# Half-width level products in alternating halves of the PP accumulator in `mix_and_route`, with the matching reads in `take` and the PE waits in `level`

A Trainium2 kernel in raw Bass, reviewed for correctness before it was run.

## The reference

~~~python
import numpy as np
import jax
import jax.numpy as jnp
def _softmax(x, axis=-1):
    return jax.nn.softmax(x, axis=axis)
def _gelu(x):
    return jax.nn.gelu(x, approximate=True)
def _silu(x):
    return jax.nn.silu(x)
def _sigmoid(x):
    return jax.nn.sigmoid(x)
def _layernorm(x, axis=-1, eps=1e-05):
    m = jnp.mean(x, axis=axis, keepdims=True)
    v = jnp.var(x, axis=axis, keepdims=True)
    return (x - m) / jnp.sqrt(v + eps)
def _scatter_add(tgt, idx, src, axis=0):
    return tgt.at[idx].add(src)
def _segment_sum(src, seg, n):
    return jax.ops.segment_sum(src, seg, n)
kernel_name = 'mk_macaron_d1_jaxref_r4_4d12ae'
def setup_inputs(seed: int=0):
    np.random.seed(seed)
    _w = jnp.asarray
    def _L0_attn_setup():
        import jax, jax.numpy as jnp
        from jax import lax
        import numpy as np
        HEAD_SIZE = 64
        D_MIX = 32
        D_DECAY = 64
        D_GATE = 64
        def _wkv6(r, k, v, w, u):
            B, T, C = r.shape
            N = HEAD_SIZE
            H = C // N
            to_h = lambda a: a.reshape(B, T, H, N).transpose(1, 0, 2, 3)
            rT, kT, vT, wT = map(to_h, (r, k, v, w))
            def step(S, inp):
                rt, kt, vt, wt = inp
                kv = kt[..., :, None] * vt[..., None, :]
                y = jnp.einsum('bhi,bhij->bhj', rt, S + u[None, :, :, None] * kv)
                S = wt[..., None] * S + kv
                return (S, y)
            S0 = jnp.zeros((B, H, N, N), r.dtype)
            _, y = lax.scan(step, S0, (rT, kT, vT, wT))
            return y.transpose(1, 0, 2, 3).reshape(B, T, C)
        key = jax.random.key(seed)
        B, T, C = (4, 512, 256)
        H = C // HEAD_SIZE
        ks = jax.random.split(key, 24)
        n = lambda i, shape, s=1.0: jax.random.normal(ks[i], shape, dtype=jnp.float32) * s
        return {'x': n(0, (B, T, C)), 'maa_x': n(1, (C,), 0.1), 'maa_w': n(2, (C,), 0.1), 'maa_k': n(3, (C,), 0.1), 'maa_v': n(4, (C,), 0.1), 'maa_r': n(5, (C,), 0.1), 'maa_g': n(6, (C,), 0.1), 'maa_w1': n(7, (C, 5 * D_MIX), 0.01), 'maa_w2': n(8, (5, D_MIX, C), 0.01), 'Wr': n(9, (C, C), C ** (-0.5)), 'Wk': n(10, (C, C), C ** (-0.5)), 'Wv': n(11, (C, C), C ** (-0.5)), 'Wo': n(12, (C, C), C ** (-0.5)), 'gate_w1': n(13, (C, D_GATE), 0.01), 'gate_w2': n(14, (D_GATE, C), 0.01), 'time_decay': n(15, (C,), 1.0) - 4.0, 'decay_w1': n(16, (C, D_DECAY), 0.01), 'decay_w2': n(17, (D_DECAY, C), 0.01), 'u': n(18, (H, HEAD_SIZE), 0.1), 'ln_g': jnp.ones((C,), jnp.float32), 'ln_b': jnp.zeros((C,), jnp.float32)}
    _L0_attn_in = _L0_attn_setup()
    def _L0_ffn_setup():
        import math
        import jax, jax.numpy as jnp
        import numpy as np
        NUM_EXPERTS = 16
        TOP_K = 2
        CAPACITY_FACTOR = 1.25
        key = jax.random.key(seed)
        k1, k2, k3, k4 = jax.random.split(key, 4)
        d, dff, E = (256, 1024, NUM_EXPERTS)
        x = jax.random.normal(k1, (4, 512, d), dtype=jnp.float32)
        router_w = jax.random.normal(k2, (E, d), dtype=jnp.float32) * d ** (-0.5)
        router_b = jnp.zeros((E,), dtype=jnp.float32)
        w1 = jax.random.normal(k3, (E, d, dff), dtype=jnp.float32) * 0.02
        b1 = jnp.zeros((E, dff), dtype=jnp.float32)
        w2 = jax.random.normal(k4, (E, dff, d), dtype=jnp.float32) * 0.02
        b2 = jnp.zeros((E, d), dtype=jnp.float32)
        return {'x': x, 'router_w': router_w, 'router_b': router_b, 'w1': w1, 'b1': b1, 'w2': w2, 'b2': b2}
    _L0_ffn_in = _L0_ffn_setup()
    _d = {'L0_attn_x': _L0_attn_in['x'], 'L0_attn_maa_x': _L0_attn_in['maa_x'], 'L0_attn_maa_w': _L0_attn_in['maa_w'], 'L0_attn_maa_k': _L0_attn_in['maa_k'], 'L0_attn_maa_v': _L0_attn_in['maa_v'], 'L0_attn_maa_r': _L0_attn_in['maa_r'], 'L0_attn_maa_g': _L0_attn_in['maa_g'], 'L0_attn_maa_w1': _L0_attn_in['maa_w1'], 'L0_attn_maa_w2': _L0_attn_in['maa_w2'], 'L0_attn_Wr': _L0_attn_in['Wr'], 'L0_attn_Wk': _L0_attn_in['Wk'], 'L0_attn_Wv': _L0_attn_in['Wv'], 'L0_attn_Wo': _L0_attn_in['Wo'], 'L0_attn_gate_w1': _L0_attn_in['gate_w1'], 'L0_attn_gate_w2': _L0_attn_in['gate_w2'], 'L0_attn_time_decay': _L0_attn_in['time_decay'], 'L0_attn_decay_w1': _L0_attn_in['decay_w1'], 'L0_attn_decay_w2': _L0_attn_in['decay_w2'], 'L0_attn_u': _L0_attn_in['u'], 'L0_attn_ln_g': _L0_attn_in['ln_g'], 'L0_attn_ln_b': _L0_attn_in['ln_b'], 'L0_ffn_router_w': _L0_ffn_in['router_w'], 'L0_ffn_router_b': _L0_ffn_in['router_b'], 'L0_ffn_w1': _L0_ffn_in['w1'], 'L0_ffn_b1': _L0_ffn_in['b1'], 'L0_ffn_w2': _L0_ffn_in['w2'], 'L0_ffn_b2': _L0_ffn_in['b2']}
    _x0 = _d['L0_attn_x']
    _d['L0_attn_x'] = jax.random.normal(jax.random.fold_in(jax.random.key(seed), 1), (8, 1024, 256), dtype=_x0.dtype)
    del _x0
    return _d
def reference(L0_attn_x, L0_attn_maa_x, L0_attn_maa_w, L0_attn_maa_k, L0_attn_maa_v, L0_attn_maa_r, L0_attn_maa_g, L0_attn_maa_w1, L0_attn_maa_w2, L0_attn_Wr, L0_attn_Wk, L0_attn_Wv, L0_attn_Wo, L0_attn_gate_w1, L0_attn_gate_w2, L0_attn_time_decay, L0_attn_decay_w1, L0_attn_decay_w2, L0_attn_u, L0_attn_ln_g, L0_attn_ln_b, L0_ffn_router_w, L0_ffn_router_b, L0_ffn_w1, L0_ffn_b1, L0_ffn_w2, L0_ffn_b2):
    def _L0_attn_ref(x, maa_x, maa_w, maa_k, maa_v, maa_r, maa_g, maa_w1, maa_w2, Wr, Wk, Wv, Wo, gate_w1, gate_w2, time_decay, decay_w1, decay_w2, u, ln_g, ln_b):
        import jax, jax.numpy as jnp
        from jax import lax
        import numpy as np
        HEAD_SIZE = 64
        D_MIX = 32
        D_DECAY = 64
        D_GATE = 64
        def _wkv6(r, k, v, w, u):
            B, T, C = r.shape
            N = HEAD_SIZE
            H = C // N
            to_h = lambda a: a.reshape(B, T, H, N).transpose(1, 0, 2, 3)
            rT, kT, vT, wT = map(to_h, (r, k, v, w))
            def step(S, inp):
                rt, kt, vt, wt = inp
                kv = kt[..., :, None] * vt[..., None, :]
                y = jnp.einsum('bhi,bhij->bhj', rt, S + u[None, :, :, None] * kv)
                S = wt[..., None] * S + kv
                return (S, y)
            S0 = jnp.zeros((B, H, N, N), r.dtype)
            _, y = lax.scan(step, S0, (rT, kT, vT, wT))
            return y.transpose(1, 0, 2, 3).reshape(B, T, C)
        B, T, C = x.shape
        H, N = (C // HEAD_SIZE, HEAD_SIZE)
        xx = jnp.concatenate([jnp.zeros_like(x[:, :1]), x[:, :-1]], axis=1) - x
        xxx = x + xx * maa_x
        lora = jnp.tanh(xxx @ maa_w1).reshape(B, T, 5, D_MIX)
        m = jnp.einsum('btfd,fdc->fbtc', lora, maa_w2)
        mw, mk, mv, mr, mg = (m[0], m[1], m[2], m[3], m[4])
        xw = x + xx * (maa_w + mw)
        xk = x + xx * (maa_k + mk)
        xv = x + xx * (maa_v + mv)
        xr = x + xx * (maa_r + mr)
        xg = x + xx * (maa_g + mg)
        r = xr @ Wr
        k = xk @ Wk
        v = xv @ Wv
        g = jnp.tanh(xg @ gate_w1) @ gate_w2
        w = time_decay + jnp.tanh(xw @ decay_w1) @ decay_w2
        wdec = jnp.exp(-jnp.exp(w))
        y = _wkv6(r, k, v, wdec, u)
        yh = y.reshape(B, T, H, N)
        mu = yh.mean(-1, keepdims=True)
        var = yh.var(-1, keepdims=True)
        yn = ((yh - mu) / jnp.sqrt(var + 0.00064)).reshape(B, T, C) * ln_g + ln_b
        return yn * g @ Wo
    def _L0_ffn_ref(x, router_w, router_b, w1, b1, w2, b2):
        import math
        import jax, jax.numpy as jnp
        import numpy as np
        NUM_EXPERTS = 16
        TOP_K = 2
        CAPACITY_FACTOR = 1.25
        E, k = (NUM_EXPERTS, TOP_K)
        B, S, d = x.shape
        tokens = B * S
        capacity = max(1, int(math.ceil(CAPACITY_FACTOR * tokens * k / E)))
        x2d = x.reshape(tokens, d)
        logits = x2d @ router_w.T + router_b
        vals, idx = jax.lax.top_k(logits, k)
        gates = jax.nn.softmax(vals, axis=-1)
        flat_e = idx.reshape(-1)
        oh = (flat_e[:, None] == jnp.arange(E)[None, :]).astype(jnp.int32)
        pos = jnp.take_along_axis(jnp.cumsum(oh, axis=0) - 1, flat_e[:, None], axis=1)[:, 0]
        kept = pos < capacity
        kept2 = kept.reshape(tokens, k)
        denom = jnp.sum(gates * kept2, axis=-1, keepdims=True)
        gates = jnp.where(kept2, gates / (denom + 1e-09), 0.0)
        slot = flat_e * capacity + pos
        slot_safe = jnp.where(kept, slot, E * capacity)
        x_rep = jnp.repeat(x2d, k, axis=0)
        buf = jnp.zeros((E * capacity + 1, d), x.dtype).at[slot_safe].set(x_rep)
        packed = buf[:E * capacity].reshape(E, capacity, d)
        h = jax.nn.gelu(jnp.einsum('ecd,edf->ecf', packed, w1) + b1[:, None, :], approximate=False)
        expert_out = jnp.einsum('ecf,efd->ecd', h, w2) + b2[:, None, :]
        eflat = expert_out.reshape(E * capacity, d)
        gathered = eflat[jnp.clip(slot, 0, E * capacity - 1)]
        w = (gates.reshape(-1) * kept.astype(x.dtype))[:, None]
        out = (gathered * w).reshape(tokens, k, d).sum(axis=1)
        return out.reshape(B, S, d)
    x = L0_attn_x
    x = x + 0.5 * _L0_ffn_ref(_layernorm(x, axis=-1), L0_ffn_router_w, L0_ffn_router_b, L0_ffn_w1, L0_ffn_b1, L0_ffn_w2, L0_ffn_b2)
    x = x + _L0_attn_ref(_layernorm(x, axis=-1), L0_attn_maa_x, L0_attn_maa_w, L0_attn_maa_k, L0_attn_maa_v, L0_attn_maa_r, L0_attn_maa_g, L0_attn_maa_w1, L0_attn_maa_w2, L0_attn_Wr, L0_attn_Wk, L0_attn_Wv, L0_attn_Wo, L0_attn_gate_w1, L0_attn_gate_w2, L0_attn_time_decay, L0_attn_decay_w1, L0_attn_decay_w2, L0_attn_u, L0_attn_ln_g, L0_attn_ln_b)
    x = x + 0.5 * _L0_ffn_ref(_layernorm(x, axis=-1), L0_ffn_router_w, L0_ffn_router_b, L0_ffn_w1, L0_ffn_b1, L0_ffn_w2, L0_ffn_b2)
    return x
_drawn_inputs = setup_inputs
def setup_inputs(seed=0):
    import zlib
    import numpy as np
    out = dict(_drawn_inputs(seed))
    spreads = {'L0_attn_ln_g': (1.0, 0.6),
     'L0_attn_ln_b': (0.0, 0.8),
     'L0_ffn_router_b': (0.0, 0.281),
     'L0_ffn_b1': (0.0, 0.296),
     'L0_ffn_b2': (0.0, 0.1)}
    factors = {'L0_attn_maa_x': 8.0,
     'L0_attn_maa_w': 200.0,
     'L0_attn_maa_k': 8.0,
     'L0_attn_maa_v': 8.0,
     'L0_attn_maa_r': 8.0,
     'L0_attn_maa_g': 8.0,
     'L0_attn_maa_w1': 8.0,
     'L0_attn_maa_w2': 8.0,
     'L0_attn_Wr': 3.97,
     'L0_attn_Wk': 3.971,
     'L0_attn_Wv': 3.966,
     'L0_attn_Wo': 3.96,
     'L0_attn_gate_w1': 3.972,
     'L0_attn_gate_w2': 3.993,
     'L0_attn_time_decay': 200.0,
     'L0_attn_decay_w1': 200.0,
     'L0_attn_decay_w2': 200.0,
     'L0_attn_u': 8.0}
    for name, (base, spread) in spreads.items():
        noise = np.random.default_rng([zlib.crc32(name.encode()), seed]).standard_normal(out[name].shape)
        drawn = base * np.exp(spread * noise) if base else spread * noise
        out[name] = jnp.asarray(drawn.astype(out[name].dtype))
    for name, factor in factors.items():
        out[name] = (out[name] * factor).astype(out[name].dtype)
    return out
~~~

## The kernel before

This version passed the check below.

Parts that the change does not touch are left out, as marked.

~~~python
import concourse.bass as bass
from concourse import mybir
from contextlib import ExitStack
F32 = mybir.dt.float32
F32R = mybir.dt.float32r
U32 = mybir.dt.uint32
ALU = mybir.AluOpType
ACT = mybir.ActivationFunctionType
AX = mybir.AxisListType
P = 128
T = 8192
SEQ = 1024
D = 256
DC = D // P
E = 16
TOPK = 2
CAP = 1280
DFF = 1024
FC = DFF // P
NT = T // P
GQ = 4
NG = NT // GQ
GT = GQ * P
BS = 256
NB = CAP // BS
H = 4
N = 64
LEVELS = 7
SKIP = 1 << 20
SLABS = CAP // P
# ... lines 31 to 47 left out
class Chain:
    def __init__(self, eng, sem, base=0):
        self.eng, self.sem, self.base, self.n = eng, sem, base, 0
    def __call__(self, ins):
        ins.then_inc(self.sem, 1)
        self.n += 1
    def settle(self):
        self.eng.wait_ge(self.sem, self.base + self.n)
def constants(nc, S):
    done, made, zeroed = S.sem("const_loaded"), S.sem("const_made"), S.sem("const_zeroed")
    numbered = S.sem("const_numbered")
    with nc.Block() as block:
# ... lines 60 to 74 left out
        def _(pool):
# ... lines 76 to 90 left out
            c.settle()
def root(act, S, var, eps, out, at):
    act.wait_ge(S.var_ready, at)
    act.activation(out, var, ACT.Sqrt, bias=eps).then_inc(S.rstd_ready, 1)
def route(nc, S, tag):
    with ExitStack() as ctx:
        def sb(name, shape, dt=F32):
            return ctx.enter_context(nc.sbuf_tensor(f"{tag}r_{name}", shape, dt))
        def ps(name, shape):
            return ctx.enter_context(nc.psum_tensor(f"{tag}r_{name}", shape, F32))
        def sem(name):
            return S.sem(f"{tag}_{name}")
        RING = 4
        XRING = 8
# ... lines 105 to 151 left out
        STEPS = range(-3, NG)
        with nc.Block() as block:
# ... lines 154 to 301 left out
            def _(pe):
                def prefix(g):
# ... lines 304 to 310 left out
                    pe.matmul(pC[u][:, :, :], S.ones[:, :], seen[u][:, :].unsqueeze(1).to_broadcast([P, GQ, E]),
                              start=False, stop=True).then_inc(prefix_ready, 1)
                def turn(g):
                    u = g % 2
# ... lines 315 to 383 left out
def experts(nc, S, tag):
    with ExitStack() as ctx:
        def sb(name, shape, dt=F32):
            return ctx.enter_context(nc.sbuf_tensor(f"{tag}e_{name}", shape, dt))
        def ps(name, shape):
            return ctx.enter_context(nc.psum_tensor(f"{tag}e_{name}", shape, F32))
        def sem(name):
            return S.sem(f"{tag}_{name}")
        HI, LO = 0, 1
        SIZES = (512, 512, 256)
        BLOCKS = len(SIZES)
        CH = BLOCKS * FC
        UNITS = CAP // BS
        NCH, NU = 2 * CH, 2 * UNITS
        LAG = 2
        SLOTS = 4
        FULL = SIZES[0]
# ... lines 401 to 453 left out
        with nc.Block() as block:
# ... lines 455 to 587 left out
            def _(pool):
# ... lines 589 to 592 left out
                def send(i, u, m):
# ... lines 594 to 604 left out
                    for q in range(2):
                        pool.indirect_dma_start(
                            S.acc[tag][:, :], bass.IndirectOffsetOnAxis(ap=to[m][:, q:q + 1], axis=0),
                            ob[m][:, q, :], None, bounds_check=T + CAP - 1, compute_op=ALU.add).then_inc(stored[m], 16)
                for k in range(4):
                    weights_high(0, 0, k)
                def step(i, first, last):
                    for u in range(2):
                        i1, u1 = (i, 1) if u == 0 else (i + 1, 0)
                        more = not (last and u == 1)
                        if not (first and u == 0):
                            send(i if u else i - 1, 1 - u, UNITS - 1)
                        if more:
                            if due(i * NCH + u * CH):
# ... lines 619 to 634 left out
            def _(dve):
# ... lines 636 to 639 left out
                def split_x(i, u, m):
                    n = u * UNITS + m
                    b = m // 2
                    r = (u * BLOCKS + b) % 2
                    ts = slice(m % 2 * BS, m % 2 * BS + BS)
                    dve.wait_ge(turned, i * NU + n + 1)
                    if m % 2 == 0 and due(i * NCH + (u * BLOCKS + b - 1) * FC):
                        dve.wait_ge(up_full, i * NCH + (u * BLOCKS + b - 1) * FC)
                    dve.tensor_copy(xT[r][HI][:, :, ts], pT[n % 2][:, :, :]).then_inc(xT_high, 1)
                    dve.wait_ge(xT_high, i * NU + n + 1)
                    dve.tensor_tensor(xT[r][LO][:, :, ts], pT[n % 2][:, :, :], xT[r][HI][:, :, ts],
                                      ALU.subtract).then_inc(xT_ready, 1)
                    if due(n + i * NU - UNITS + 1):
                        dve.wait_ge(stored[m], i * 64 + u * 32)
                    dve.scalar_tensor_tensor(out=gate[m][:, :], in0=xp[m][:, :, FIRST],
                                             scalar=S.iota_f[:, bass.ds(i * 2 + u, 1)], in1=xp[m][:, :, GATE01],
                                             op0=ALU.is_equal, op1=ALU.mult).then_inc(gate_part, 1)
                    dve.tensor_copy(to[m][:, :], xp[m][:, :, TOKEN].bitcast(U32))
                    dve.wait_ge(gate_part, i * NU + n + 1)
                    dve.tensor_tensor(gate[m][:, :], gate[m][:, :], xp[m][:, :, GATE1], ALU.add).then_inc(xp_free, 1)
# ... lines 660 to 665 left out
                def out(i, u, m):
                    n = i * NU + (u * UNITS + m)
                    b = m // 2
                    if m == units(b)[-1]:
                        dve.wait_ge(chunk_down, i * NCH + (u * BLOCKS + b + 1) * FC)
                    else:
                        dve.wait_ge(half_full, i * 4 + (2 * u + b + 1))
                    if due(n - UNITS + 1):
                        dve.wait_ge(stored[m], i * 64 + u * 32)
                    if m == 0:
                        dve.wait_ge(b2_loaded[u], i * 16 + 16)
                    banks = slice(2 * (m % 2), 2 * (m % 2) + 2)
                    dve.tensor_tensor(ob[m][:, :, :], pO[:, banks, D:2 * D],
                                      b2[u][:, :].unsqueeze(1).to_broadcast([P, 2, D]), ALU.add).then_inc(out_part, 1)
                    dve.wait_ge(out_part, n + 1)
                    dve.tensor_tensor(ob[m][:, :, :], pO[:, banks, 0:D], ob[m][:, :, :],
                                      ALU.add).then_inc(out_ready, 1)
                for k in range(2):
                    weights_low(0, 0, k)
                for m in units(0):
                    split_x(0, 0, m)
                for k in range(2, 4):
                    weights_low(0, 0, k)
                def step(i, first, last):
                    for c in range(NCH):
                        u, b, f = place(c)
                        if f == 1 and not (first and c < FC):
                            u0, b0, _ = place(c - FC)
                            for m in units(b0):
                                out(i if c >= FC else i - 1, u0, m)
                        split_h(i, c)
                        u1, b1, over = after(u, b)
                        if f in (3, 5) and not (over and last):
                            j = f // 2 - 1
                            if j < len(units(b1)):
                                split_x(i + 1 if over else i, u1, units(b1)[j])
                        if b < 2 and f in (4, 7) and not (last and u == 1):
                            weights_low(i if u == 0 else i + 1, 1 - u, 2 * b + f // 7)
                    if last:
                        for m in units(BLOCKS - 1):
                            out(i, 1, m)
                loop_with_ends(dve, E // 2, step)
def finish(nc, S):
    written = S.sem("written")
    with nc.Block() as block:
        @block.sync
        def _(sp):
            parts = 8
            n = T // parts
            for j in range(parts):
                sp.dma_start(S.out[j * n:(j + 1) * n, :], S.acc["b"][j * n:(j + 1) * n, :]).then_inc(written, 16)
            sp.wait_ge(written, parts * 16)
def mix_and_route(nc, S):
    with ExitStack() as ctx:
        def sb(name, shape, dt=F32):
            return ctx.enter_context(nc.sbuf_tensor(f"m_{name}", shape, dt))
        def sem(name):
            return S.sem(f"m_{name}")
        XIN, XOUT, RING = 4, 3, 3
        xin = [sb(f"xin{u}", [P, GQ, D]) for u in range(XIN)]
        xout = [sb(f"xout{u}", [P, GQ, D]) for u in range(XOUT)]
        st = sb("st", [P, GQ, 6])
        mv = sb("mv", [P, GQ, 2])
        rstd = [sb(f"rstd{u}", [P, GQ]) for u in range(2)]
        shift = [sb(f"shift{u}", [P, GQ]) for u in range(2)]
        xT = [sb(f"xT{u}", [P, DC, GT + 1]) for u in range(2)]
        xx = sb("xx", [P, DC, GT])
        xxx = sb("xxx", [P, DC, GT])
        lora = sb("lora", [P, GT])
        lorag = sb("lorag", [N, GT // 2])
        TMP = 3
        tmp = [sb(f"tmp{j}", [P, GT]) for j in range(TMP)]
        xf = [sb(f"xf{f}", [P, DC, GT]) for f in range(5)]
        twg = [sb(f"twg{u}", [P, GT]) for u in range(2)]
        wl = sb("wl", [P, DC * GT])
        W = sb("W", [P, DC * GT])
        part_of = [W] + [sb(f"tot{l}", [P, DC * GT >> l]) for l in range(1, LEVELS)]
        whole = [sb(f"whole{u}", [P, DC * GQ]) for u in range(2)]
        RP = [sb(f"RP{u}", [P, DC, GT]) for u in range(2)]
        KS = [sb(f"KS{u}", [P, DC, GT]) for u in range(2)]
        RU = sb("RU", [P, DC, GT])
        V = [sb(f"V{u}", [P, GQ, D]) for u in range(2)]
        G = [sb(f"G{u}", [P, GQ, D]) for u in range(2)]
        A = sb("A", [P, 2 * 2 * GQ, N])
        Af = sb("Af", [P, 2 * 2 * GQ, P])
        KR = sb("KR", [P, GQ, D])
        xn = KR
        St = sb("St", [P, 2 * GQ, 2, N])
        Y = sb("Y", [P, GQ, D])
        Y2 = sb("Y2", [P, GQ, D])
        Gb = KR
        ygT = sb("ygT", [P, DC, GT])
        var = sb("var", [P, GQ * H])
        mvar = sb("mvar", [P, GQ * H])
        minus_half = sb("minus_half", [P, GQ * H])
        rvar = sb("rvar", [P, GQ * H])
        row = [sb(f"row{u}", [P, GQ, ROW]) for u in range(RING)]
        sidx = [sb(f"sidx{u}", [P, GQ, TOPK], U32) for u in range(RING)]
        xTr = ygT
        rst = sb("rst", [P, GQ, 6])
        rmv = sb("rmv", [P, GQ, 2])
        rrstd = sb("rrstd", [P, GQ])
# ... lines 768 to 797 left out
        PP = ctx.enter_context(nc.psum_tensor("m_PP", [P, 2, GT], F32))
        PT = ctx.enter_context(nc.psum_tensor("m_PT", [P, 2, GT], F32))
        NBK = 4
        B = [ctx.enter_context(nc.psum_tensor(f"m_B{k}", [P, GT], F32)) for k in range(NBK)]
        ch_d, maa_w1_d, maa_w2_d, square, gw1_d, gw2_d, dw1_d, dw2_d, ln_g_d, ln_b_d = S.mix_weights
        strip = lambda w, f: w[:, :, 32 * f:32 * f + 32]
        STRIPS = [0, 4, 1, 2]
        REST = 3
# ... lines 806 to 824 left out
        rate_ready, w_ready, tot_done, rp_done, ks_done = (
            sem(n) for n in ("rate_ready", "w_ready", "tot_done", "rp_done", "ks_done"))
        prod_ready, prod_used, af_ready, av_done = (sem(n) for n in ("prod_ready", "prod_used", "af_ready", "av_done"))
        state_done, y_ready, gates_ready, yg_ready, yr_ready = (
            sem(n) for n in ("state_done", "y_ready", "gates_ready", "yg_ready", "yr_ready"))
# ... lines 830 to 840 left out
        STEPS = range(-2, NG + 3)
        live = lambda g: 0 <= g < NG
        tiles = lambda g: slice(g * GQ, (g + 1) * GQ)
        KRT, IN, ROUTE, YG = "KRT", "IN", "ROUTE", "YG"
        turns, fills, roots, turn_of = {}, {}, {}, [0] * NBK
# ... lines 846 to 875 left out
        def drained(eng, name, g):
            if live(g):
                k, n = fills[name, g]
                eng.wait_ge(free[k], n + 1)
        def drains(ins, name, g):
            ins.then_inc(free[fills[name, g][0]], 1)
        def turned(eng, name, g):
            if live(g):
# ... lines 884 to 889 left out
        def chunks(g):
            return GQ if g % 2 == 0 else GQ - 1
        def mix_of(m):
            return (STRIPS[m // 4 * 2 + m % 2], m // 2 % 2) if m < 8 else (REST, m - 8)
        last_use = {0: "DW", 4: "GW", 1: "K1", 2: "V1", 3: "R1"}
        mixes = {f: 1 + max(m for m in range(10) if mix_of(m)[0] == f) for f in range(5)}
# ... lines 896 to 899 left out
        def pieces(l):
            return (part_of[l] if l < LEVELS else None)[:, :].rearrange("p (b h) -> p b h", h=2)
        with nc.Block() as block:
            @block.sync
# ... lines 904 to 923 left out
            def _(dve):
# ... lines 925 to 956 left out
                def centre_wv():
# ... lines 958 to 962 left out
                    c.settle()
                    dve.tensor_tensor(by_head, by_head, wv_mean[:, :].unsqueeze(2).to_broadcast([P, DC * H, N]),
                                      ALU.subtract).then_inc(wv_centred, 1)
                def differences(g):
                    untied(dve, IN, g)
                    drained(dve, "M9", g - 1)
                    x = xT[g % 2]
                    c(dve.tensor_tensor(xx[:, :, :], x[:, :, 0:GT], x[:, :, 1:GT + 1], ALU.subtract))
                    c.settle()
                    filled(dve, "LG", g - 1)
                    for k in range(DC):
                        dve.scalar_tensor_tensor(out=xxx[:, k, :], in0=xx[:, k, :], scalar=ch[:, 0, k:k + 1],
                                                 in1=x[:, k, 1:GT + 1], op0=ALU.mult,
                                                 op1=ALU.add).then_inc(xxx_ready, 1)
                def mix_in(g, m):
                    f, k = mix_of(m)
                    filled(dve, f"M{m}", g)
                    hold(dve, mixed, g * 10 + m - TMP + 1)
                    drains(dve.scalar_tensor_tensor(out=tmp[m % TMP][:, :], in0=bank(f"M{m}", g)[:, :],
                                                    scalar=ch[:, 1 + f, k:k + 1], in1=xx[:, k, :],
                                                    op0=ALU.add, op1=ALU.mult), f"M{m}", g)
                def clamp(g, k):
                    name = ("WA", "WB")[k]
                    hold(dve, w_ready, g)
                    filled(dve, name, g)
                    drains(dve.tensor_scalar(wl[:, k * GT:(k + 1) * GT], bank(name, g)[:, :], ch[:, 6, k:k + 1],
                                             10.0, ALU.add, ALU.min), name, g)
                def take(g, n):
                    dve.wait_ge(prod_ready, g * 8 + n + 1)
                    if n == 0:
                        hold(dve, af_ready, g * 3)
                        hold(dve, prod_used, g * 7)
                        if g == 0:
                            dve.wait_ge(masks_made, 1)
                            dve.wait_ge(cleared, 1)
                    else:
                        dve.wait_ge(prod_used, g * 7 + n)
                    S.apart(dve)
                    to, frm = A[:, :, :], PP[:, :, :].rearrange("p h (a n) -> p (h a) n", n=N)
                    if n == 0:
                        ins = dve.copy_predicated(to, diag[:, :].unsqueeze(1).to_broadcast([P, 16, N]), frm)
                    else:
                        l = n - 1
                        right = lambda t: t.rearrange("p a (b h s) -> p a b h s", h=2, s=1 << l)[:, :, :, 1, :]
                        mask = lev[:, l, :].rearrange("p (b h s) -> p b h s", h=2, s=1 << l)[:, :, 1, :]
                        ins = dve.copy_predicated(right(to), mask.unsqueeze(1).to_broadcast([P, 16, N >> n, 1 << l]),
                                                  right(frm))
                    ins.then_inc(prod_used, 1)
                def decay_right(g, l):
                    dve.wait_ge(prod_ready, g * 8 + l + 2)
                    if l == 0:
                        dve.wait_ge(w_ready, g + 1)
                    else:
                        dve.wait_ge(tot_done, g * 7 + l)
                        dve.wait_ge(rp_done, g * 7 + l)
                    rp = split(flat(RP[g % 2]), l)
                    dve.tensor_tensor(rp[:, :, 1, :], rp[:, :, 1, :],
                                      pieces(l)[:, :, 0:1].to_broadcast([P, DC * GT >> (l + 1), 1 << l]),
                                      ALU.mult).then_inc(rp_done, 1)
                def decay_left(g, l):
                    dve.wait_ge(prod_ready, g * 8 + l + 2)
                    if l:
                        dve.wait_ge(tot_done, g * 7 + l)
                        dve.wait_ge(ks_done, g * 7 + l)
                    ks = split(flat(KS[g % 2]), l)
                    dve.tensor_tensor(ks[:, :, 0, :], ks[:, :, 0, :],
                                       pieces(l)[:, :, 1:2].to_broadcast([P, DC * GT >> (l + 1), 1 << l]),
                                       ALU.mult).then_inc(ks_done, 1)
                def state(g):
                    filled(dve, "U", g)
                    hold(dve, tot_done, g * 7 + 7)
                    filled(dve, "Y1", g - 1)
                    u = bank("U", g)[:, :].rearrange("p (q r n) -> p q r n", r=2, n=N)
                    for q in range(chunks(g)):
                        hold(dve, state_done, states(g) + 2 * q)
                        at = g % 2 * GQ + q
                        for r in range(2):
                            dve.scalar_tensor_tensor(
                                out=St[:, at + 1, r, :], in0=St[:, at, r, :],
                                scalar=whole[g % 2][:, r * GQ + q:r * GQ + q + 1], in1=u[:, q, r, :],
                                op0=ALU.mult, op1=ALU.add).then_inc(state_done, 1)
                    dve.wait_ge(state_done, states(g) + 2 * chunks(g))
                    dve.sem_inc(free[fills["U", g][0]], 1)
                def spread(g):
                    drained(dve, "Y0", g)
                    drained(dve, "Y1", g)
                    c(dve.tensor_reduce(var[:, :], heads(Y2), AX.X, ALU.add))
                    c.settle()
                    hold(dve, rvar_ready, g)
                    dve.tensor_scalar(mvar[:, :], var[:, :], 1.0 / N, 0.00064, ALU.mult, ALU.add).then_inc(var_ready, 1)
                def gated(g):
                    dve.wait_ge(yg_ready, g + 1)
                    dve.wait_ge(rvar_ready, g + 1)
                    c(dve.tensor_tensor(heads(Y2), heads(Y), rvar[:, :].unsqueeze(2).to_broadcast([P, GQ * H, N]),
                                        ALU.mult))
                    c.settle()
                    dve.tensor_tensor(Y2[:, :, :], Y2[:, :, :], Gb[:, :, :], ALU.add).then_inc(yr_ready, 1)
                def add_out(g, a):
# ... lines 1061 to 1063 left out
                    filled(dve, f"O{a}", g)
                    qs = slice(2 * a, 2 * a + 2)
                    drains(dve.tensor_tensor(xout[g % XOUT][:, qs, :], xin[g % XIN][:, qs, :],
                                             bank(f"O{a}", g)[:, :].rearrange("p (q d) -> p q d", d=D),
# ... lines 1068 to 1073 left out
                def choose(g):
                    u = g % 2
                    filled(dve, "L", g)
                    drains(dve.tensor_tensor(logit[:, :, :], bank("L", g)[:, 0:GQ * E].rearrange("p (q e) -> p q e", e=E),
                                             S.rb[:, :].unsqueeze(1).to_broadcast([P, GQ, E]), ALU.add), "L", g)
                    drained(dve, "L", g)
                    S.apart(dve)
# ... lines 1081 to 1091 left out
                    c(dve.tensor_tensor(
                        oh[u][:, :, :],
                        S.iota_f[:, :].unsqueeze(1).to_broadcast([P, GQ * TOPK, E]),
                        ef[u][:, :, :].rearrange("p q k -> p (q k)").unsqueeze(2).to_broadcast([P, GQ * TOPK, E]),
                        ALU.is_equal))
                    c.settle()
# ... lines 1098 to 1109 left out
                def places(g):
# ... lines 1111 to 1114 left out
                    drains(dve.tensor_tensor(pex[:, :, :].rearrange("p (q k) e -> p q k e", k=TOPK), ohk,
                                             pC.unsqueeze(2).to_broadcast([P, GQ, TOPK, E]), ALU.mult), "C", g)
                def assign(g):
                    u, w = g % 2, g % RING
# ... lines 1119 to 1160 left out
                for s in STEPS:
                    L, F, X, K, R, Z = s, s + 1, s + 2, s - 1, s - 2, s - 3
# ... lines 1163 to 1221 left out
            def _(pool):
# ... lines 1223 to 1296 left out
                for s in STEPS:
                    if s == -1:
                        pool.wait_ge(weights_loaded, 16 * len(loads))
                    L, F, X, K, R, Z = s, s + 1, s + 2, s - 1, s - 2, s - 3
# ... lines 1301 to 1331 left out
            def _(act):
                def untie(name, g, to):
                    turned(act, name, g)
                    act.copy(to, PT[:, :, :]).then_inc(pt_free, 1)
                def key_rows(g):
                    filled(act, "U", g - 1)
# ... lines 1338 to 1366 left out
                def outputs(g):
                    hold(act, yr_ready, g)
                    turned(act, YG, g - 1)
                    for h in range(2):
                        filled(act, f"Y{h}", g)
                        src = bank(f"Y{h}", g)[:, :].rearrange("p (a n) -> p a n", n=N)
                        at = lambda t: heads(t).rearrange("p (a h) n -> p a h n", h=2)[:, :, h, :]
                        act.copy(at(Y), src).then_inc(y_ready, 1)
                        drains(act.activation(at(Y2), src, ACT.Square), f"Y{h}", g)
                def low(g, name, to):
                    filled(act, "M9", g - 1)
                    filled(act, name, g)
                    drains(act.activation(to, bank(name, g)[0:to.shape[0], 0:to.shape[1]], ACT.Tanh), name, g)
                def narrow(g):
                    filled(act, "WB", g - 2)
                    filled(act, "G1", g - 2)
                    for name, rows in (("DW", slice(0, N)), ("GW", slice(N, P))):
                        filled(act, name, g)
                        drains(act.activation(twg[g % 2][rows, :], bank(name, g)[rows, :], ACT.Tanh), name, g)
                def keys(g):
                    turned(act, KRT, g - 2)
# ... lines 1388 to 1419 left out
                def assemble_left(g):
                    act.wait_ge(prod_ready, g * 8 + 8)
                    hold(act, av_done, g)
                    if g == 0:
                        act.wait_ge(cleared, 1)
                    act.copy(Af[0:N, :, N:P], PP[0:N, :, :].rearrange("p h (a n) -> p (h a) n", n=N)).then_inc(af_ready, 1)
                def assemble(g):
                    act.wait_ge(prod_used, g * 7 + 7)
                    act.copy(Af[0:N, :, 0:N], A[0:N, :, :]).then_inc(af_ready, 1)
                    act.copy(Af[N:P, :, N:P], A[N:P, :, :]).then_inc(af_ready, 1)
# ... lines 1430 to 1432 left out
                for s in STEPS:
                    L, F, X, K, R = s, s + 1, s + 2, s - 1, s - 2
# ... lines 1435 to 1449 left out
                        filled(act, "O1", K - 1)
                        untie(ROUTE, R, xTr[:, :, :])
                    if live(L):
                        gates(L, 1)
                    if live(X):
                        arrived(X)
                    if live(F):
                        decays(F)
                    if live(K):
                        outputs(K)
                    if live(F):
                        values(F)
                        queries(F)
                    if live(R):
                        shares(R)
                    if live(X):
                        low(X, "LA", lora[:, :])
                    if live(L):
                        assemble_left(L)
                    if live(X):
                        low(X, "LG", lorag[:, :])
                    if live(K):
                        filled(act, "O1", K - 1)
                        filled(act, "L", R)
                        untie(YG, K, ygT[:, :, :])
                    if live(L):
                        assemble(L)
            @block.tensor
            def _(pe):
                def fill(name, g):
                    k, n = fills[name, g]
                    hold(pe, free[k], n)
                    return B[k]
                def fills_up(ins, name, g):
                    ins.then_inc(full[fills[name, g][0]], 1)
                def level(g, n):
                    ks, rp = KS[g % 2], RP[g % 2] if n else RU
                    if n == 0:
                        for name in ("K0", "K1", "R0", "R1"):
                            drained(pe, name, g)
                        hold(pe, af_ready, (g - 1) * 3 + 1)
                    else:
                        pe.wait_ge(prod_used, g * 7 + n)
                        if n > 1:
                            pe.wait_ge(rp_done, g * 7 + n - 1)
                            pe.wait_ge(ks_done, g * 7 + n - 1)
                    S.apart(pe)
                    for r in range(2):
                        for q in range(GQ):
                            to = slice((r * GQ + q) * N, (r * GQ + q + 1) * N)
                            for c in range(2 if n < 7 else 1):
                                ts = slice(q * P + c * N, q * P + c * N + N)
                                ss = ts if n < 7 else slice(q * P + N, q * P + P)
                                for h in range(2):
                                    rows = slice(h * N, h * N + N)
                                    t = pe.matmul(PP[c * N:c * N + N, h, to], ks[rows, r, ts], rp[rows, r, ss],
                                                  start=True, stop=True, skip_group_check=True)
                    t.then_inc(prod_ready, 1)
                def turn(name, g, src, to):
                    hold(pe, pt_free, turns[name, g])
                    for q in range(GQ):
                        for k in range(DC):
                            t = pe.transpose(to(q, k), src(q, k), S.ident[:, :])
                    t.then_inc(pt_full, 1)
                by_channel = lambda q, k: PT[:, k, q * P:(q + 1) * P]
                def turn_keys(g):
                    pe.wait_ge(ks_done, g * 7 + 7)
                    turn(KRT, g, lambda q, r: KS[g % 2][:, r, q * P:(q + 1) * P],
                         lambda q, r: PT[:, q // 2, (q % 2) * D + r * P:(q % 2) * D + (r + 1) * P])
                def turn_in(g):
                    pe.wait_ge(xn_ready, g + 1)
                    turn(IN, g, lambda q, k: xn[:, q, k * P:(k + 1) * P], by_channel)
                def turn_route(g):
                    pe.wait_ge(rown_ready, g + 1)
                    turn(ROUTE, g, lambda q, k: row[g % RING][:, q, k * P:(k + 1) * P], by_channel)
                def turn_out(g):
                    pe.wait_ge(yr_ready, g + 1)
                    turn(YG, g, lambda q, k: Y2[:, q, k * P:(k + 1) * P], by_channel)
                def updates(g):
                    untied(pe, KRT, g)
                    drained(pe, "V0", g)
                    drained(pe, "V1", g)
                    b = fill("U", g)
                    for q in range(chunks(g)):
                        for r in range(2):
                            for h in range(2):
                                cs = slice(r * P + h * N, r * P + h * N + N)
                                t = pe.matmul(b[h * N:h * N + N, q * P + r * N:q * P + r * N + N], KR[:, q, cs],
                                              V[g % 2][:, q, cs], start=True, stop=True, skip_group_check=True)
                    fills_up(t, "U", g)
                def inside(g):
                    pe.wait_ge(af_ready, g * 3 + 3)
                    for h in range(2):
                        b = fill(f"Y{h}", g)
                        for q in range(GQ):
                            for r in range(2):
                                cs = slice(r * P + h * N, r * P + h * N + N)
                                t = pe.matmul(b[:, q * P + r * N:q * P + r * N + N], Af[:, h * 8 + r * GQ + q, :],
                                              V[g % 2][:, q, cs], start=(q == 0 and r == 0), stop=False,
                                              skip_group_check=True)
                    t.then_inc(av_done, 1)
                def across(g):
                    pe.wait_ge(rp_done, g * 7 + 7)
                    hold(pe, state_done, states(g) + 2 * (GQ - 1))
                    for q in range(GQ):
                        for r in range(2):
                            for h in range(2):
                                rows = slice(h * N, h * N + N)
                                t = pe.matmul(bank(f"Y{h}", g)[:, q * P + r * N:q * P + r * N + N],
                                              RP[g % 2][rows, r, q * P:(q + 1) * P], St[rows, g % 2 * GQ + q, r, :],
                                              start=False, stop=(q == GQ - 1 and r == 1), skip_group_check=True)
                                if q == GQ - 1 and r == 1:
                                    fills_up(t, f"Y{h}", g)
# ... lines 1563 to 1568 left out
                def low_rest(g):
                    b = fill("LG", g)
                    for k in range(DC):
                        for a in range(2):
                            t = pe.matmul(b[32 * a:32 * a + 32, 0:GT // 2], maa_w1[:, k, P + 32 * a:P + 32 * a + 32],
                                          xxx[:, k, a * GT // 2:(a + 1) * GT // 2], start=(k == 0), stop=(k == 1),
                                          tile_position=(0, 32 * a), skip_group_check=True)
                    fills_up(t, "LG", g)
                def mixes_of(g, ms):
                    drained(pe, "LA", g)
                    for m in ms:
# ... lines 1580 to 1582 left out
                        fills_up(pe.matmul(b[:, :], maa_w2[32 * j:32 * j + 32, k * P:(k + 1) * P],
                                           lora[32 * j:32 * j + 32, :], start=True, stop=True,
                                           tile_position=(32 * j, 0)), f"M{m}", g)
                def mixes_of_rest(g):
                    drained(pe, "LG", g)
                    for a in range(2):
                        for k in range(DC):
                            j = k ^ a
                            b = bank(f"M{8 + k}", g) if a else fill(f"M{8 + k}", g)
                            t = pe.matmul(b[:, j * GT // 2:(j + 1) * GT // 2], maa_w2r[32 * j:32 * j + 32, k * P:(k + 1) * P],
                                          lorag[32 * j:32 * j + 32, :], start=True, stop=True, tile_position=(32 * j, 0))
                            if a:
                                fills_up(t, f"M{8 + k}", g)
                            else:
                                t.then_inc(rest_half, 1)
                        pe.wait_ge(rest_half, g * 2 + 2)
# ... lines 1599 to 1614 left out
                def rate(g, k):
                    name = ("WA", "WB")[k]
                    drained(pe, "DW", g)
                    b = fill(name, g)
                    fills_up(pe.matmul(b[:, :], dgw2[0:N, k * P:(k + 1) * P], twg[g % 2][0:N, :], start=True, stop=True),
                             name, g)
                def values(g):
# ... lines 1622 to 1624 left out
                    for a in range(2):
                        b = fill(f"V{a}", g)
                        for q in range(2):
                            for k in range(DC):
                                ts = slice((2 * a + q) * P, (2 * a + q + 1) * P)
                                t = pe.matmul(b[:, q * D:(q + 1) * D], xf[2][:, k, ts], Wv[:, k, :],
                                              start=(k == 0), stop=(k == 1))
                        fills_up(t, f"V{a}", g)
                def gates(g, a):
                    drained(pe, "GW", g)
                    b = fill(f"G{a}", g)
                    for q in range(2):
                        ts = slice((2 * a + q) * P, (2 * a + q + 1) * P)
                        t = pe.matmul(b[:, q * D:(q + 1) * D], twg[g % 2][N:P, ts], dgw2[N:P, :], start=True, stop=True)
                    fills_up(t, f"G{a}", g)
# ... lines 1640 to 1667 left out
                for s in STEPS:
                    if s == -2:
                        pe.wait_ge(weights_loaded, 16 * len(loads))
                    L, F, X, K, R = s, s + 1, s + 2, s - 1, s - 2
# ... lines 1672 to 1738 left out
class Shared:
# ... lines 1740 to 1742 left out
    def sem(self, name):
        s = self.nc.alloc_semaphore(name=name)
# ... lines 1745 to 1754 left out
    def empty_rows(self, eng, tag, j):
        slab = self.slots[tag].rearrange("(e j p) d -> j p e d", e=E, p=P)[j]
        eng.dma_start(slab, self.empty[:, j, :].unsqueeze(1).to_broadcast([P, E, ROW])).then_inc(self.emptied[tag][j], 16)
    def check(self, n, want, what):
        assert n == want, (what, n, want)
def program(nc, x, rwT, rb, w1, b1T, w2, b2, chvec, maa_w1, maa_w2, Wr, Wk, Wv, Wo, gw1, gw2, dw1, dw2,
            ln_g, ln_b, out):
    with ExitStack() as ctx:
        S = Shared(nc, ctx)
        def sb(name, shape, dt=F32):
            return ctx.enter_context(nc.sbuf_tensor(name, shape, dt))
# ... lines 1766 to 1773 left out
        for a in "ab":
            S.slots[a] = nc.dram_tensor(f"slots_{a}", [E * CAP, ROW], F32, kind="Internal").ap()
            S.acc[a] = nc.dram_tensor(f"acc_{a}", [T + CAP, D], F32, kind="Internal").ap()
# ... lines 1777 to 1805 left out
def kernel(**inputs):
# ... lines 1807 to 1831 left out
    args = [nc.dram_tensor(k, a.shape, mybir.dt.from_np(a.dtype), kind="ExternalInput").ap()
            for k, a in arrays.items()]
    out = nc.dram_tensor("out", (T, D), F32, kind="ExternalOutput").ap()
# ... lines 1835 to 1838 left out
~~~

## The change

Levels 1 to 6 of the intra-chunk product only use the columns in the right half of each block. The matmul therefore now streams just those 32 of every 64 columns and writes them packed. Odd and even levels go to different 32-column halves of each 64-column slot in `PP`. The tensor engine can then start a level once the take two levels back is done, instead of waiting for the latest one.

~~~diff
--- before.py
+++ after.py
@@ -721,8 +721,9 @@
             return ctx.enter_context(nc.sbuf_tensor(f"m_{name}", shape, dt))
         def sem(name):
             return S.sem(f"m_{name}")
         XIN, XOUT, RING = 4, 3, 3
+        HALF = N // 2
         xin = [sb(f"xin{u}", [P, GQ, D]) for u in range(XIN)]
         xout = [sb(f"xout{u}", [P, GQ, D]) for u in range(XOUT)]
         st = sb("st", [P, GQ, 6])
         mv = sb("mv", [P, GQ, 2])
@@ -1004,10 +1005,10 @@
                     else:
                         l = n - 1
                         right = lambda t: t.rearrange("p a (b h s) -> p a b h s", h=2, s=1 << l)[:, :, :, 1, :]
                         mask = lev[:, l, :].rearrange("p (b h s) -> p b h s", h=2, s=1 << l)[:, :, 1, :]
-                        ins = dve.copy_predicated(right(to), mask.unsqueeze(1).to_broadcast([P, 16, N >> n, 1 << l]),
-                                                  right(frm))
+                        half = frm[:, :, n % 2 * HALF:n % 2 * HALF + HALF].rearrange("p a (b s) -> p a b s", s=1 << l)
+                        ins = dve.copy_predicated(right(to), mask.unsqueeze(1).to_broadcast([P, 16, N >> n, 1 << l]), half)
                     ins.then_inc(prod_used, 1)
                 def decay_right(g, l):
                     dve.wait_ge(prod_ready, g * 8 + l + 2)
                     if l == 0:
@@ -1488,23 +1489,27 @@
                         for name in ("K0", "K1", "R0", "R1"):
                             drained(pe, name, g)
                         hold(pe, af_ready, (g - 1) * 3 + 1)
                     else:
-                        pe.wait_ge(prod_used, g * 7 + n)
+                        pe.wait_ge(prod_used, g * 7 + (n - 1 if 1 < n < 7 else n))
                         if n > 1:
                             pe.wait_ge(rp_done, g * 7 + n - 1)
                             pe.wait_ge(ks_done, g * 7 + n - 1)
                     S.apart(pe)
                     for r in range(2):
                         for q in range(GQ):
-                            to = slice((r * GQ + q) * N, (r * GQ + q + 1) * N)
+                            at = (r * GQ + q) * N
                             for c in range(2 if n < 7 else 1):
                                 ts = slice(q * P + c * N, q * P + c * N + N)
                                 ss = ts if n < 7 else slice(q * P + N, q * P + P)
                                 for h in range(2):
                                     rows = slice(h * N, h * N + N)
-                                    t = pe.matmul(PP[c * N:c * N + N, h, to], ks[rows, r, ts], rp[rows, r, ss],
-                                                  start=True, stop=True, skip_group_check=True)
+                                    out, by = PP[c * N:c * N + N, h, at:at + N], rp[rows, r, ss]
+                                    if 0 < n < 7:
+                                        out = PP[c * N:c * N + N, h, at + n % 2 * HALF:at + n % 2 * HALF + HALF].rearrange(
+                                            "p (b s) -> p b s", s=1 << (n - 1))
+                                        by = by.rearrange("p (b h s) -> p b h s", h=2, s=1 << (n - 1))[:, :, 1, :]
+                                    t = pe.matmul(out, ks[rows, r, ts], by, start=True, stop=True, skip_group_check=True)
                     t.then_inc(prod_ready, 1)
                 def turn(name, g, src, to):
                     hold(pe, pt_free, turns[name, g])
                     for q in range(GQ):
~~~

## The check

The check is the build for the chip, then a run in the instruction-level simulator with its race detector on. The run must end, and the outputs must be finite and agree with the reference within bounds. The ways it can end:

A. it passes
B. a data race: two accesses to the same memory (SBUF, PSUM or DRAM) that nothing orders, a PSUM bank conflict among them
C. a semaphore race: a wait that different increments can meet, or an increment or clear that is not ordered with a wait and can change what the wait sees
D. deadlock or hang: instructions wait on each other for ever, whether the build finds the cycle, the simulator stops, or the run times out
E. NaN or inf turns up in an output or on the way
F. wrong values: finite, but they differ from the reference by more than the check allows
G. a read of memory that was never written or still holds another tile's data, or an access out of bounds
H. the build refuses the kernel: no space, an operand or instruction that the hardware rules do not allow, or a check of the builder such as low-precision accumulation
I. the chip stops the program with an error

## The review, before the run

**Ordering on PP (highest risk).** `PP` is `[P, 2, GT]` fp32 with `GT = 512`. Each `h` is therefore exactly one 2 KiB bank, holding eight 64-column slots. Levels 0 to 6 write both banks on all 128 partitions, and every `take` reads both banks on all 128 partitions. The parity offset `n % 2 * HALF` moves 32 columns inside the slot and stays in the same bank.

The old wait, `prod_used >= g*7 + n`, meant that take n-1 had finished. The new wait for n = 2..6 is `g*7 + n - 1`, which means only that take n-2 has finished.

Take g = 0, n = 3:
- PE waits for `prod_used >= 2`, which takes 0 and 1 satisfy.
- PE also waits for `rp_done >= 2` and `ks_done >= 2`, which the decays of l = 1 satisfy.
- `take(0, 2)` is the increment that brings `prod_used` to 3, and level 3 does not wait for it.
- Level 3 writes columns 32:64, 96:128 and so on, while take 2 reads 0:32, 64:96 and so on. The addresses are disjoint, but the banks and quadrants are the same.

**Can the decay semaphores order it anyway?** `decay_right(g, 1)` and `take(g, 2)` both wait for `prod_ready >= g*8 + 3`. If DVE ran take 2 before the l = 1 decays, in-order completion would make `rp_done` cover the take.

The DVE step body is not shown. Takes run n = 0..6 and decays run l = 0..6, and `decay(l)` waits for level l+1. The natural loop is take(l), decay_right(l), decay_left(l), which puts decay 1 before take 2. The relaxed wait also gains time only in that order. PE is then released into level 3 just as DVE starts take 2.

The Trainium skill's "PSUM — Partial Sum Buffer" page says that a TensorE write and a VectorE read of one bank and quadrant collide even at disjoint columns, and must be guarded by bank. Nothing shown provides that guard for n = 2..6.

**Same-address reuse.** Level n overwrites the half that take n-2 read, and `g*7 + n - 1` covers it. Level 1 waits for take 0, which reads the full width. Level 7 keeps `g*7 + 7`, and level 0 keeps `af_ready`. These are safe.

**Counts.** There are 7 `prod_used` and 8 `prod_ready` increments per group, unchanged and each from one engine. Waits were only loosened, so no new deadlock appears, and since each of these two semaphores is raised by one engine, no semaphore ambiguity appears on them either.

**Shapes.**
- For n = 1, `out` is 32×1 and `by` is 32×1 with step 2. For n = 6 both are 1×32.
- In `take`, `half` is `[P, 16, 32 >> l, 1 << l]`. This equals the mask's `N >> n` by `1 << l`, and `right(to)`.
- The packed order (b, s) is the same on the write and read sides, so the values match.

**RP and KS.** The decay of l waits for level l+1 to finish reading. Level n waits for the decays of l = n-2. This is unchanged and safe.

**Uninitialised reads.** Each take reads only the columns its own level wrote, on both `c` halves of the partitions. Starting a group clears written bits over the bank but keeps its data, as it already did with eight slots per bank.

**PE row tiles.** `rows` for h = 0 and 1 still go to different banks, so row tiles do not meet in one bank.

**Build rules.** The moving operand has at most two free dims, the output is contiguous within one bank, and the dtypes are unchanged.

**Least trust:** `pe.wait_ge(prod_used, g * 7 + (n - 1 if 1 < n < 7 else n))`. It treats two halves of one bank as two buffers.

Chances: A 0.14, B 0.78, C 0.01, D 0.01, E 0.01, F 0.02, G 0.01, H 0.01, I 0.01.

Forecast: B.

## The result

The version failed with a data race.

~~~text
PsumBankConflict: PSUM bank conflict (core 0): PE WRITE(m_PP) and the earlier DVE READ(m_PP) both use PSUM bank 0, partitions 0-31, and nothing orders them: the earlier instruction is DVE instruction #1773 and engine PE is only synchronized with DVE instructions through #1772. Two engines may not access one 2048-byte PSUM bank within the same 32-partition quadrant at the same time, reads included and whether or not their bytes overlap (here partitions 0-127 on DVE and 0-63 on PE): the bank is one single-ported RAM per partition and the hardware does not arbitrate. On trn2 the NEFF runs to completion and NRT reports TRAINIUM_NC_ERROR_TYPE_PSUM_COLLISION (NRT_EXEC_COMPLETED_WITH_ERR, code 1004), a colliding read can return corrupted data and a colliding Activation or DVE write is mostly dropped; measured for every pairing of a PE write, an Activation read or write and a DVE read or write in one block, clean across quadrants and across banks. Order the two with a semaphore wait, or put them on different banks. (neuron-cc's scheduler fences such pairs, in a pass concourse does not run; Tile serializes the accesses to each PSUM bank.)
Prior Instruction I-8207 : DVE CopyPredicated out=[dt.float32@m_A_set+1:[[1024, 128], [2, 512]]] in=[dt.int32@m_lev_set+1:[[384, 128], [0, 16], [2, 32]], dt.float32@m_PP_set+32:[[1024, 128], [64, 16], [1, 32]]]  update:S[m_prod_used]++1
Current Instruction I-15443 :  PE Matmult out=[dt.float32@m_PP_set:[[1024, 64], [1, 32]]] in=[dt.float32@m_RP0_set+2:[[1024, 64], [4, 16], [1, 2]], dt.float32@m_KS0_set:[[1024, 64], [1, 64]]] start_tensor_calc=True stop_tensor_calc=True tile_size=(64, 64) tile_position=(0, 0) 
~~~

## The repair

A later version passed the same check. Against the failing version:

~~~diff
--- before.py
+++ after.py
@@ -1000,19 +1000,19 @@
                         dve.wait_ge(prod_used, g * 7 + n)
                     S.apart(dve)
                     to, frm = A[:, :, :], PP[:, :, :].rearrange("p h (a n) -> p (h a) n", n=N)
                     if n == 0:
                         ins = dve.copy_predicated(to, diag[:, :].unsqueeze(1).to_broadcast([P, 16, N]), frm)
                     else:
                         l = n - 1
                         right = lambda t: t.rearrange("p a (b h s) -> p a b h s", h=2, s=1 << l)[:, :, :, 1, :]
                         mask = lev[:, l, :].rearrange("p (b h s) -> p b h s", h=2, s=1 << l)[:, :, 1, :]
-                        half = frm[:, :, n % 2 * HALF:n % 2 * HALF + HALF].rearrange("p a (b s) -> p a b s", s=1 << l)
+                        half = frm[:, :, 0:HALF].rearrange("p a (b s) -> p a b s", s=1 << l)
                         ins = dve.copy_predicated(right(to), mask.unsqueeze(1).to_broadcast([P, 16, N >> n, 1 << l]), half)
                     ins.then_inc(prod_used, 1)
                 def decay_right(g, l):
                     dve.wait_ge(prod_ready, g * 8 + l + 2)
                     if l == 0:
                         dve.wait_ge(w_ready, g + 1)
                     else:
                         dve.wait_ge(tot_done, g * 7 + l)
                         dve.wait_ge(rp_done, g * 7 + l)
@@ -1484,34 +1484,34 @@
                 def fills_up(ins, name, g):
                     ins.then_inc(full[fills[name, g][0]], 1)
                 def level(g, n):
                     ks, rp = KS[g % 2], RP[g % 2] if n else RU
                     if n == 0:
                         for name in ("K0", "K1", "R0", "R1"):
                             drained(pe, name, g)
                         hold(pe, af_ready, (g - 1) * 3 + 1)
                     else:
-                        pe.wait_ge(prod_used, g * 7 + (n - 1 if 1 < n < 7 else n))
+                        pe.wait_ge(prod_used, g * 7 + n)
                         if n > 1:
                             pe.wait_ge(rp_done, g * 7 + n - 1)
                             pe.wait_ge(ks_done, g * 7 + n - 1)
                     S.apart(pe)
                     for r in range(2):
                         for q in range(GQ):
                             at = (r * GQ + q) * N
                             for c in range(2 if n < 7 else 1):
                                 ts = slice(q * P + c * N, q * P + c * N + N)
                                 ss = ts if n < 7 else slice(q * P + N, q * P + P)
                                 for h in range(2):
                                     rows = slice(h * N, h * N + N)
                                     out, by = PP[c * N:c * N + N, h, at:at + N], rp[rows, r, ss]
                                     if 0 < n < 7:
-                                        out = PP[c * N:c * N + N, h, at + n % 2 * HALF:at + n % 2 * HALF + HALF].rearrange(
+                                        out = PP[c * N:c * N + N, h, at:at + HALF].rearrange(
                                             "p (b s) -> p b s", s=1 << (n - 1))
                                         by = by.rearrange("p (b h s) -> p b h s", h=2, s=1 << (n - 1))[:, :, 1, :]
                                     t = pe.matmul(out, ks[rows, r, ts], by, start=True, stop=True, skip_group_check=True)
                     t.then_inc(prod_ready, 1)
                 def turn(name, g, src, to):
                     hold(pe, pt_free, turns[name, g])
                     for q in range(GQ):
                         for k in range(DC):
                             t = pe.transpose(to(q, k), src(q, k), S.ident[:, :])
~~~

## Which parts matter

Each of these was run through the same check:

- only the part of the repair at lines 1009 to 1009 (from `half = frm[:, :, n % 2 * HALF:n % 2 * HALF + HALF].rearrange("p a (b s`) of the failing version: failed with a data race, as before
- only the part of the repair at lines 1493 to 1493 (from `pe.wait_ge(prod_used, g * 7 + (n - 1 if 1 < n < 7 else n))`) of the failing version: passed the check
- only the part of the repair at lines 1508 to 1508 (from `out = PP[c * N:c * N + N, h, at + n % 2 * HALF:at + n % 2 * HALF + HAL`) of the failing version: failed with a data race, as before

## Why

**The fault.** The change gives odd and even levels different 32-column halves of each `PP` slot:

`out = PP[c * N:c * N + N, h, at + n % 2 * HALF:at + n % 2 * HALF + HALF].rearrange(`

It then loosens the PE wait as if those halves were two buffers:

`pe.wait_ge(prod_used, g * 7 + (n - 1 if 1 < n < 7 else n))`

`PP` is `[P, 2, GT]` in fp32 with `GT = 512`, so each `h` fills one 2048-byte bank. Both halves of every slot lie in that bank, on the same partitions. The halves keep bytes apart but not banks.

**Reading the message.** The DVE instruction reads `m_PP_set+32` with a `[1, 32]` run per slot, and its output and mask have offset 1 and step 2. That is `n % 2 * HALF = 32` and `s = 1`, so it is `take(g, 1)`. The PE instruction writes `m_PP_set` from column 0 and reads `m_RP0_set+2` as `[4, 16], [1, 2]`. That is `s = 2`, so `n = 2`. Its output covers partitions 0 to 63, which is the `c = 0`, `h = 0` matmul for `r = 0`, `q = 0`. `RP0` and `KS0` make `g` even.

**The order.**
1. Level 2 waits for `prod_used >= g * 7 + 1`, which `take(g, 0)` meets.
2. It waits for `rp_done` and `ks_done` at `g * 7 + 1`, which the decays of l = 0 meet.
3. `take(g, 1)` supplies the increment to `g * 7 + 2`, and level 2 no longer waits for it.

The tool says PE is synchronized with DVE "through #1772" and the take is #1773. The DVE work that released PE therefore ended just before the take. PE may write bank 0 while DVE reads it.

**The repair.** The single line `pe.wait_ge(prod_used, g * 7 + n)` is the cure, and the run with only that line passed. Each group adds one increment per take, so `g * 7 + n` means that takes 0 to n-1 are done, and no take is still reading the bank when level n starts. This is real ordering and does not merely silence the checker. It gives up the intended overlap and keeps the narrower matmul.

The other two lines, `frm[:, :, 0:HALF]` and `at:at + HALF`, put levels 1 to 6 in the left half. Each alone failed as before, so neither alone removes the race. With the wait restored, the alternation has no remaining purpose. Either of them alone would make an odd level write one half and its take read the other. Those runs stopped at the race, so that effect was not shown.

**A fix that keeps the overlap** would need the level's write and the earlier take's read to be in different banks or quadrants whenever they can coincide. `PP` takes two banks, `PT` two and the four `B` tensors four, which is all eight. A second buffer in other banks would need banks given up elsewhere (not run).

**Not settled.** The message shows one conflict. The same loosened wait applies to n = 3 to 6, but no run shows those pairs. The text of instruction #1772 is not printed.

## On a chip

It could do harm on the chip. The Trainium skill's "PSUM — Partial Sum Buffer" page says a TensorE write and a VectorE read in one bank and quadrant raise `PSUM_COLLISION` even at disjoint columns, that the run ends with status 1004, and that colliding reads mostly get wrong data. Whether the two overlap in time on a given run is not shown.

## The review in hindsight

The review was right. The deciding step was to work out that each `h` of `PP` is one full bank, so that "The parity offset `n % 2 * HALF` moves 32 columns inside the slot and stays in the same bank." It then counted the loosened wait and named exactly the line whose repair alone passes.

It also asked whether `rp_done` and `ks_done` could order the take by accident. The DVE step body is left out, so it argued that the decays of one level come before the next take. The message bears this out for the reported pair: PE is synchronized through #1772 and the take is #1773.

Its worked example used level 3 against take 2. The first pair reported was level 2 against take 1, the lowest level in the range "n = 2..6" that the review gave. That is a difference of example and not an error.

## What to carry to other kernels

When a PSUM tensor is split to double-buffer it, check that the two parts lie in different 2 KiB banks or different 32-partition quadrants. Disjoint columns of one bank on the same partitions are not two buffers for two engines. When a wait between engines is loosened, count which instruction supplies the last increment it still requires. Then check whether any other semaphore on the path covers the access that was dropped, since an increment from work just before that access does not.
